# A change to a kernel

A Trainium2 kernel in Tile for eight cores. Each change is traced through the code before it is run; then its result is given, and at the end why.

## The inputs

From the reference program:

~~~python
kernel_name = 'mk_hybrid_d1_jaxref_r8_50ffb7'
~~~

The reference program's inputs, by name, type and shape, before any split over the cores:

~~~text
L0_attn_a_x: bfloat16 [16, 256, 128]
L0_attn_a_Wq: bfloat16 [128, 128]
L0_attn_a_Wk: bfloat16 [128, 128]
L0_attn_a_Wv: bfloat16 [128, 128]
L0_attn_a_Wo: bfloat16 [128, 128]
L0_attn_a_bo: bfloat16 [128]
L0_attn_a_rel_emb: bfloat16 [32, 16]
L0_attn_b_Wq: bfloat16 [128, 1024]
L0_attn_b_Wkv: bfloat16 [128, 2048]
L0_attn_b_Wout: bfloat16 [1024, 128]
L0_attn_b_bout: bfloat16 [128]
L0_ffn_gate_w: bfloat16 [16, 128]
L0_ffn_Wg: bfloat16 [16, 256, 128]
L0_ffn_Wu: bfloat16 [16, 256, 128]
L0_ffn_Wd: bfloat16 [16, 128, 256]
L0_ffn_Ws_g: bfloat16 [256, 128]
L0_ffn_Ws_u: bfloat16 [256, 128]
L0_ffn_Ws_d: bfloat16 [128, 256]
~~~

## The kernel

This version passes the check below.

~~~python
import math
from contextlib import nullcontext
import ml_dtypes
import numpy as np
import concourse.bass as bass
from concourse import mybir
from concourse.ap import AP
F32 = mybir.dt.float32
BF = mybir.dt.bfloat16
FH = mybir.dt.float16
FR = mybir.dt.float32r
U32 = mybir.dt.uint32
ACTF = mybir.ActivationFunctionType
OP = mybir.AluOpType
AX = mybir.AxisListType
PSUM = bass.MemoryType.PSUM
NEG = -1.0e30
def input_shard_spec():
    return {"L0_attn_a_x": (("core_a", "core_b", "hbm"), None, None)}
def _const_arrays():
    cols = {}
    parts = []
    pos = 0
    def put(name, a):
        nonlocal pos
        full = np.zeros((128, a.shape[1]), np.float32)
        full[: a.shape[0]] = a
        cols[name] = (pos, a.shape[1])
        parts.append(full)
        pos += a.shape[1]
    put("ident", np.eye(128, dtype=np.float32))
    put("rev", np.eye(128, dtype=np.float32)[::-1])
    split = pos
    p = np.arange(128)
    put("triu", (p[:, None] <= p[None, :]).astype(np.float32))
    e = np.arange(16)
    put("wmask", np.tile((e[None, None, :] == 4 * np.arange(4)[None, :, None] + (p // 32)[:, None, None]).reshape(128, 64), (1, 1)).astype(np.float32))
    put("slot", np.tile(np.repeat(np.arange(1, 33, dtype=np.float32), 16)[None, :], (128, 1)))
    pair = (p % 32) // 2
    inv = 1.0 / 10000.0 ** (np.arange(0, 32, 2, dtype=np.float64) / 32)
    ang = np.arange(256)[None, :] * inv[pair][:, None]
    put("cos", np.cos(ang))
    put("sin", np.sin(ang) * np.where(p % 2 == 0, -1.0, 1.0)[:, None])
    n = np.arange(384) - 127
    nn = np.maximum(n, 1).astype(np.float32)
    large = 16 + (np.log(nn / np.float32(16)).astype(np.float32) / np.float32(math.log(8.0)) * np.float32(16)).astype(np.int32)
    bucket = np.where(n < 16, np.maximum(n, 0), np.minimum(large, 31))
    oh = np.zeros((33, 384), np.float32)
    for m in range(384):
        if n[m] >= 0:
            oh[bucket[m], m] = 1.0
        else:
            oh[32, m] = NEG
    return np.concatenate(parts, axis=1).astype(ml_dtypes.bfloat16), cols, split, oh.astype(ml_dtypes.bfloat16)
def chain(*gens):
    for g in gens:
        yield from g
def drive(*streams):
    todo = [[t, n, g] for n, (t, g) in enumerate(streams)]
    while todo:
        cur = min(todo, key=lambda e: (e[0], e[1]))
        try:
            cur[0] += next(cur[2])
        except StopIteration:
            todo.remove(cur)
class Gen:
    def __init__(self, tc, ins, outs, pools):
        self.tc, self.nc, self.ins, self.outs = tc, tc.nc, ins, outs
        self.per, self.wk, self.sm, self.ps2, self.ps1, ps0 = pools
        bank = ps0.tile([128, 512], F32, name="bank")
        self.misc = [bank[:, 128 * b : 128 * b + 128] for b in range(2)]
    def mm(self, *a, **k):
        self.last_mm = self.nc.tensor.matmul(*a, **k).ins
        return self.last_mm
    def cst(self, name, rows=128):
        o, w = self.cols[name]
        return self.ct[0:rows, o : o + w]
    def setup(self):
        nc, per, ins = self.nc, self.per, self.ins
        arr, self.cols, cut, buck = _const_arrays()
        xb = per.tile([128, 4, 128], BF, name="xb")
        xs = ins["L0_attn_a_x"][:].rearrange("b (s p) d -> p b s d", p=128)
        self.ct = per.tile([128, arr.shape[1]], BF, name="ct")
        tab = nc.inline_tensor(arr, name="cst_tab")
        btab = nc.inline_tensor(buck, name="cst_bucket")
        bk = per.tile([33, 384], BF, name="bk")
        rel = per.tile([33, 16], BF, name="rel")
        nc.vector.memset(rel[:], 1.0)
        wa = per.tile([128, 4, 128], BF, name="wa")
        self.wa = wa
        nc.sync.dma_start(out=bk[:], in_=btab[:])
        nc.scalar.dma_start(out=rel[0:32, :], in_=ins["L0_attn_a_rel_emb"][:])
        nc.sync.dma_start(out=xb[:, 0:2, :], in_=xs[:, 0])
        nc.sync.dma_start(out=xb[:, 2:4, :], in_=xs[:, 1])
        nc.scalar.dma_start(out=self.ct[:, 0:cut], in_=tab[:, 0:cut])
        nc.scalar.dma_start(out=wa[:, 1, :], in_=ins["L0_attn_a_Wk"][:])
        nc.scalar.dma_start(out=wa[:, 0, :], in_=ins["L0_attn_a_Wq"][:])
        nc.scalar.dma_start(out=wa[:, 2, :], in_=ins["L0_attn_a_Wv"][:])
        self.xb = xb
        self.x = [per.tile([128, 2, 128], F32, name=f"x{b}") for b in range(2)]
        self.den = per.tile([128, 136], F32, name="den")
        self.ones = per.tile([128, 128], BF, name="ones")
        nc.vector.memset(self.ones[:], 1.0)
        self.warm = per.tile([128, 512], BF, name="warm")
        nc.vector.memset(self.warm[:], 1.0)
        self.mhalf = per.tile([128, 2], F32, name="mhalf")
        nc.vector.memset(self.mhalf[:], -0.5)
        self.onesf = per.tile([32, 128], F32, name="onesf")
        nc.vector.memset(self.onesf[:], 1.0)
        self.va = []
        for b in range(2):
            v = per.tile([128, 2, 16, 18], FH, name=f"va{b}")
            nc.vector.memset(v[:], 1.0)
            self.va.append(v)
        self.wkm = per.tile([128, 4, 128], BF, name="wkm")
        nc.vector.memset(self.wkm[:], 0.0)
        for k in range(4):
            nc.vector.tensor_copy(
                self.wkm[:, k].rearrange("p (g k e) -> p g k e", g=4, k=4)[:, :, k, :],
                wa[:, 1, :].rearrange("p (g k e) -> p g k e", g=4, k=4)[:, :, k, :],
            )
        pt = self.ps1.tile([128, 512], F32, name="pj")
        self.mm(pt[0:16, 0:384], lhsT=rel[:], rhs=bk[:], start=True, stop=True)
        tb = per.tile([16, 384], BF, name="tb")
        nc.scalar.copy(tb[:], pt[0:16, 0:384])
        junk = self.ps1.tile([128, 512], F32, name="pj")
        for _ in range(8):
            self.mm(junk[:], lhsT=self.ones[:], rhs=self.warm[:], start=True, stop=True)
        scr = nc.dram_tensor("toeplitz", [16, 384], BF)
        nc.sync.dma_start(out=scr[:], in_=tb[:])
        self.tp = per.tile([128, 16, 256], BF, name="tp")
        for k in range(4):
            nc.sync.dma_start(out=self.tp[:, k:16:4, :], in_=AP(scr, 384 * k, [[1, 128], [384 * 4, 4], [1, 256]]))
        nc.sync.dma_start(out=wa[:, 3, :], in_=ins["L0_attn_a_Wo"][:])
        bias = per.tile([1, 2, 128], BF, name="bias")
        nc.sync.dma_start(out=bias[:, 0, :], in_=ins["L0_attn_a_bo"][:].rearrange("(o d) -> o d", o=1))
        nc.sync.dma_start(out=bias[:, 1, :], in_=ins["L0_attn_b_bout"][:].rearrange("(o d) -> o d", o=1))
        self.bias = bias
        def transposed(name, src, rows, cols):
            t = per.tile([128, cols // 128, rows], BF, name=name)
            nc.sync.dma_start_transpose(out=t[:], in_=src)
            return t
        nc.sync.dma_start(out=self.ct[:, cut:], in_=tab[:, cut:])
        self.gwT = transposed("gwT", ins["L0_ffn_gate_w"][:], 16, 128)
        self.wsg = transposed("wsg", ins["L0_ffn_Ws_g"][:], 256, 128)
        self.wsu = transposed("wsu", ins["L0_ffn_Ws_u"][:], 256, 128)
        self.wg = transposed("wg", ins["L0_ffn_Wg"][:].rearrange("e f d -> (e f) d"), 4096, 128)
        self.wu = transposed("wu", ins["L0_ffn_Wu"][:].rearrange("e f d -> (e f) d"), 4096, 128)
        self.wsd = transposed("wsd", ins["L0_ffn_Ws_d"][:], 128, 256)
        self.wd = transposed("wd", ins["L0_ffn_Wd"][:].rearrange("e d f -> (e d) f"), 2048, 256)
        wq = per.tile([128, 1024], BF, name="wq")
        nc.sync.dma_start(out=wq[:], in_=ins["L0_attn_b_Wq"][:])
        wkv = per.tile([128, 2048], BF, name="wkv")
        nc.sync.dma_start(out=wkv[:], in_=ins["L0_attn_b_Wkv"][:])
        self.wo = per.tile([128, 8, 128], BF, name="wo")
        nc.sync.dma_start(out=self.wo[:], in_=ins["L0_attn_b_Wout"][:].rearrange("(c p) d -> p c d", p=128))
        self.wqk = (wq, wkv)
        self.wv = wkv
    def consts_a(self):
        nc, per = self.nc, self.per
        self.identf = per.tile([128, 128], F32, name="identf")
        nc.vector.tensor_copy(self.identf[:], self.cst("ident"))
    def consts_late(self):
        nc, per = self.nc, self.per
        self.woa = per.tile([128, 128], F32, name="woa")
        nc.gpsimd.tensor_copy(self.woa[:], self.wa[:, 3, :])
        self.identh = per.tile([128, 128], FH, name="identh")
        nc.gpsimd.tensor_copy(self.identh[:], self.cst("ident"))
        self.gwf = per.tile([128, 16], F32, name="gwf")
        self.mean = per.tile([128, 128], BF, name="mean")
        nc.gpsimd.memset(self.mean[:], 1.0 / 128)
    def gate_weights(self):
        nc = self.nc
        with self.tc.issue_after(self.mark):
            pt = self.ps1.tile([128, 512], F32, name="pj")
            self.mm(pt[:, 0:16], lhsT=self.mean[:], rhs=self.gwT[:, 0, :], start=True, stop=True)
        nc.vector.tensor_tensor(self.gwf[:], self.gwT[:, 0, :], pt[:, 0:16], OP.subtract)
    def rope_weights(self):
        nc, per = self.nc, self.per
        self.wrot = per.tile([128, 2, 3, 512], BF, name="wrot")
        with self.tc.issue_after(self.rs_mark):
            self.rope_copies()
    def rope_copies(self):
        nc = self.nc
        for i, w in enumerate(self.wqk):
            w4 = w[:, 0:1024].rearrange("p (h v r two) -> p h v r two", h=16, v=2, two=2)
            o = self.wrot[:, i].rearrange("p v (h r two) -> p v h r two", h=16, two=2)
            nc.gpsimd.tensor_copy(o[:, 0], w4[:, :, 0])
            nc.gpsimd.tensor_copy(o[:, 1, :, :, 0], w4[:, :, 0, :, 1])
            nc.gpsimd.tensor_copy(o[:, 1, :, :, 1], w4[:, :, 0, :, 0])
            nc.gpsimd.tensor_copy(o[:, 2], w4[:, :, 1])
    def load_x(self, b):
        self.nc.vector.tensor_copy(self.x[b][:], self.xb[:, 2 * b : 2 * b + 2, :])
    def stats(self, b, mult=1.0):
        nc, sm = self.nc, self.sm
        x = self.x[b]
        st = sm.tile([128, 2, 6], F32, name="st")
        mv = sm.tile([128, 2, 2], F32, name="mv")
        for s in range(2):
            d = nc.vector.bn_stats(out=st[:, s, :], in_=x[:, s, :])
        for s in range(2):
            d = nc.vector.bn_aggr(out=mv[:, s, :], in_=st[:, s, :])
        ve = sm.tile([128, 2], F32, name="ve")
        nc.vector.tensor_scalar(ve[:], mv[:, :, 1], scalar1=1e-5, scalar2=mult, op0=OP.add, op1=OP.mult)
        rs = sm.tile([128, 2], F32, name="rs")
        d = nc.gpsimd.tensor_tensor(rs[:], ve[:], self.mhalf[:], OP.pow)
        return mv, rs
    def norm(self, b, dtype, mult=1.0, eng=None, st=None):
        nc, wk = self.nc, self.wk
        x = self.x[b]
        mv, rs = st or self.stats(b, mult)
        xn = wk.tile([128, 2, 128], dtype, name="xn" if dtype == F32 else "xnh")
        for s in range(2):
            (eng or nc.vector).tensor_scalar(xn[:, s, :], x[:, s, :], scalar1=mv[:, s, 0:1], scalar2=rs[:, s : s + 1], op0=OP.subtract, op1=OP.mult)
        return xn
    def flip(self, xn):
        pt = self.ps1.tile([128, 512], F32, name="pj")
        for s in range(2):
            self.nc.tensor.transpose(pt[:, s * 128 : s * 128 + 128], in_=xn[:, s, :], identity=self.identf[:])
        return pt[:, 0:256]
    def transpose_to(self, dst, srcs, copy, dtype=BF):
        pt = self.ps1.tile([128, 1024], dtype, name="pj")
        n = len(srcs) * 128
        for i, s in enumerate(srcs):
            self.nc.tensor.transpose(pt[:, i * 128 : i * 128 + 128], in_=s, identity=self.identh[:] if dtype == FH else self.cst("ident"))
        copy(dst, pt[:, 0:n])
    def row_max_neg(self, mx):
        nc = self.nc
        nm = self.sm.tile([128, 2, 16], BF, name="nm")
        nc.vector.tensor_scalar(nm[:], mx[:], scalar1=-1.0, scalar2=None, op0=OP.mult)
        pt = self.ps1.tile([128, 1024], BF, name="pj")
        for qt in range(2):
            nc.tensor.transpose(pt[0:16, qt * 128 : qt * 128 + 128], in_=nm[:, qt, :], identity=self.cst("ident"))
        o = self.wk.tile([128, 256], BF, name="nmT")
        nc.vector.memset(o[:], 0.0)
        nc.vector.tensor_copy(o[0:16, :], pt[0:16, 0:256])
        return o
    def pick(self, h):
        return self.cst("ident")[:, h : h + 1].to_broadcast([128, 128])
    def check(self, flag):
        nc, sm = self.nc, self.sm
        cl = self.wk.tile([128, 136], F32, name="cl", tag="den")
        nc.vector.tensor_scalar(cl[:, 0:64], self.den[:, 0:64], scalar1=1e-25, scalar2=1e3, op0=OP.max, op1=OP.min)
        nc.vector.tensor_scalar(cl[:, 64:136], self.den[:, 64:136], scalar1=1e-25, scalar2=1e25, op0=OP.max, op1=OP.min)
        nc.vector.tensor_tensor(cl[:], cl[:], self.den[:], OP.not_equal)
        bad = sm.tile([128, 1], BF, name="bad")
        nc.vector.tensor_reduce(out=bad[:], in_=cl[:], axis=AX.X, op=OP.max)
        pt = self.ps1.tile([128, 512], F32, name="pj")
        self.mm(pt[0:1, 0:1], lhsT=bad[:], rhs=self.ones[:, 0:1], start=True, stop=True)
        nc.vector.tensor_copy(flag, pt[0:1, 0:1])
    def bias_a(self, sc, h0, mark=None):
        nc = self.nc
        rev = self.cst("rev")
        with self.tc.issue_after(mark) if mark else nullcontext():
            for gg in range(2):
                h = h0 + 4 * gg
                self.mm(sc[:, gg, 0:256], lhsT=rev, rhs=self.tp[:, h, :], start=True, stop=False, skip_group_check=True)
                self.mm(sc[:, gg, 256:384], lhsT=rev, rhs=self.tp[:, h, 0:128], start=False, stop=False, skip_group_check=True)
    def attn_a(self, b, safe):
        nc, wk, sm = self.nc, self.wk, self.sm
        x, va = self.x[b], self.va[b]
        xT = self.flip(self.norm(b, F32, mult=8 ** 0.5))
        hi = wk.tile([128, 256], BF, name="hi")
        lo = wk.tile([128, 256], BF, name="lo")
        nc.scalar.copy(hi[:], xT)
        nc.vector.tensor_tensor(lo[:], xT, hi[:], OP.subtract)
        hl = (hi, lo)
        yield 3.5
        pq = self.ps1.tile([128, 512], F32, name="pj")
        for k in range(2):
            self.mm(pq[:, 0:256], lhsT=self.wa[:, 0, :], rhs=hl[k][:], start=k == 0, stop=k == 1)
        qT = wk.tile([128, 256], FR, name="qT")
        nc.vector.tensor_copy(qT[:], pq[:, 0:256])
        pk = self.ps2.tile([128, 4, 256], F32, name="sc")
        for t in range(4):
            for k in range(2):
                last = self.mm(pk[:, t, :], lhsT=self.wkm[:, t, :], rhs=hl[k][:], start=k == 0, stop=k == 1)
        self.mark = last
        pv = self.ps1.tile([128, 512], F32, name="pj")
        for s in range(2):
            for kk in range(2):
                self.mm(pv[:, s * 128 : s * 128 + 128], lhsT=hl[kk][:, s * 128 : s * 128 + 128], rhs=self.wa[:, 2, :], start=kk == 0, stop=kk == 1)
        pv4 = pv[:, 0:256].rearrange("p (s h e) -> p s h e", s=2, h=16)
        nc.scalar.activation(va[:, :, :, 0:8], pv4, ACTF.Copy, scale=8 ** 0.25)
        nc.vector.scalar_tensor_tensor(out=va[:, :, :, 8:16], in0=pv4, scalar=8 ** 0.25, in1=va[:, :, :, 0:8], op0=OP.mult, op1=OP.subtract)
        km = wk.tile([128, 4, 256], FR, name="km")
        for half in range(2):
            nc.scalar.copy(km[:, 2 * half : 2 * half + 2], pk[:, 2 * half : 2 * half + 2])
        yield 2.0
        rev = self.cst("rev")
        nmT = None
        if safe:
            mx = sm.tile([128, 2, 16], F32, name="mx")
            for qt in range(2):
                nk = 128 * (qt + 1)
                for k in range(4):
                    for gp in range(2):
                        sc = self.ps2.tile([128, 2, 512], F32, name="sc")
                        for gg in range(2):
                            g = 2 * gp + gg
                            h = 4 * g + k
                            for kt in range(qt + 1):
                                o = (qt - kt) * 128
                                self.mm(sc[:, gg, kt * 128 : kt * 128 + 128], lhsT=self.tp[:, h, o : o + 128], rhs=rev, start=True, stop=False, skip_group_check=True)
                                self.mm(sc[:, gg, kt * 128 : kt * 128 + 128], lhsT=qT[32 * g : 32 * g + 32, qt * 128 : qt * 128 + 128], rhs=km[32 * g : 32 * g + 32, k, kt * 128 : kt * 128 + 128], start=False, stop=True, skip_group_check=True)
                        h0 = 8 * gp + k
                        nc.vector.tensor_reduce(out=mx[:, qt, h0 : h0 + 5 : 4], in_=sc[:, :, 0:nk], axis=AX.X, op=OP.max)
            nmT = self.row_max_neg(mx)
        pT = wk.tile([128, 16, 384], FH, name="pTa", tag="pT")
        av = []
        def weigh(k, gp):
            if not av:
                av.extend(self.ps1.tile([128, 512], F32, name="pj") for _ in range(2))
            for h in (8 * gp + k, 8 * gp + k + 4):
                for qt in range(2):
                    for kt in range(qt + 1):
                        o = qt * 128 if kt == 0 else 256
                        self.mm(av[qt][:, h * 18 : h * 18 + 17], lhsT=pT[:, h, o : o + 128], rhs=va[:, kt, h, 0:17], start=kt == 0, stop=kt == qt, skip_group_check=True)
        for k in range(4):
            for gp in range(2):
                sc = self.ps2.tile([128, 2, 512], F32, name="sc")
                h0 = 8 * gp + k
                if k == 0:
                    self.bias_a(sc, h0, self.mark)
                else:
                    self.bias_a(sc, h0)
                for gg in range(2):
                    h = h0 + 4 * gg
                    if safe:
                        self.mm(sc[:, gg, 0:256], lhsT=self.pick(h), rhs=nmT[:], start=False, stop=False, skip_group_check=True)
                        self.mm(sc[:, gg, 256:384], lhsT=self.pick(h), rhs=nmT[:, 128:256], start=False, stop=False, skip_group_check=True)
                for kt in range(2):
                    for gg in range(2):
                        r = 32 * (2 * gp + gg)
                        o = sc[:, gg, 0:256] if kt == 0 else sc[:, gg, 256:384]
                        last = self.mm(o, lhsT=km[r : r + 32, k, kt * 128 : kt * 128 + 128], rhs=qT[r : r + 32, kt * 128 : 256], start=False, stop=kt == 1, skip_group_check=True)
                nc.scalar.activation(pT[:, h0 : h0 + 5 : 4, :], sc[:, :, 0:384], ACTF.Exp)
                self.mark = last
                if (k, gp) != (0, 0):
                    weigh(k if gp else k - 1, 1 - gp)
                yield 0.9
        rl = self.den[:, b * 32 : b * 32 + 32].rearrange("p (q h o) -> p q h o", q=2, o=1)
        at = wk.tile([128, 2, 128], F32, name="at")
        weigh(3, 1)
        for qt in range(2):
            av4 = av[qt][:, 0:288].rearrange("p (h e) -> p h e", e=18)
            nc.vector.reciprocal(rl[:, qt], av4[:, :, 16:17])
            a4 = at[:, qt].rearrange("p (h e) -> p h e", e=8)
            nc.vector.tensor_reduce(out=a4, in_=av4[:, :, 0:16].rearrange("p h (k e) -> p h e k", k=2), axis=AX.X, op=OP.add)
            nc.vector.tensor_tensor(a4, a4, rl[:, qt].to_broadcast([128, 16, 8]), OP.mult)
            yield 0.9
        aTp = self.flip(at)
        aT = wk.tile([128, 256], F32, name="aT")
        nc.scalar.copy(aT[:], aTp)
        po = self.ps1.tile([128, 512], F32, name="pj")
        for s in range(2):
            self.mm(po[:, s * 128 : s * 128 + 128], lhsT=aT[:, s * 128 : s * 128 + 128], rhs=self.woa[:], start=True, stop=False)
            self.mm(po[:, s * 128 : s * 128 + 128], lhsT=self.ones[0:1, :], rhs=self.bias[:, 0, :], start=False, stop=True)
        nc.vector.tensor_tensor(x[:].rearrange("p s d -> p (s d)"), x[:].rearrange("p s d -> p (s d)"), po[:, 0:256], OP.add)
        yield 1.5
    def attn_b(self, b, safe, after=None):
        nc, wk, sm = self.nc, self.wk, self.sm
        x = self.x[b]
        xn = self.norm(b, FH)
        xt = wk.tile([128, 256], FH, name="xt")
        self.transpose_to(xt[:], [xn[:, s, :] for s in range(2)], nc.vector.tensor_copy, FH)
        yield 3.0
        o, _ = self.cols["cos"]
        cs = self.ct[:, o : o + 512]
        rot = wk.tile([128, 4, 2, 256], FH, name="rot")
        pas = wk.tile([128, 4, 2, 256], FH, name="pas")
        vb = wk.tile([128, 2, 1024], FH, name="vb")
        pT = wk.tile([128, 16, 512], BF, name="pTb", tag="pT")
        att = wk.tile([128, 2, 1024], FH, name="att")
        aT = wk.tile([128, 8, 256], FH, name="aTb", tag="att")
        rl = self.den[:, 64 + b * 32 : 96 + b * 32].rearrange("p (q h o) -> p q h o", q=2, o=1)
        def keys(t):
            sc = self.ps2.tile([128, 2, 512], F32, name="sc")
            for i in range(2):
                for v in range(2):
                    self.mm(sc[:, i, v * 256 : v * 256 + 256], lhsT=self.wrot[:, i, v, t * 128 : t * 128 + 128], rhs=xt[:], start=True, stop=True)
            pp = self.ps1.tile([128, 512], F32, name="pj")
            for i in range(2):
                self.mm(pp[:, i * 256 : i * 256 + 256], lhsT=self.wrot[:, i, 2, t * 128 : t * 128 + 128], rhs=xt[:], start=True, stop=True)
            tmp = wk.tile([128, 2, 512], FH, name="tmp")
            nc.vector.tensor_tensor(tmp[:], sc[:], cs.unsqueeze(1).to_broadcast([128, 2, 512]), OP.mult)
            (nc.vector if t == 0 else nc.gpsimd).tensor_tensor(rot[:, t, :, :], tmp[:, :, 0:256], tmp[:, :, 256:512], OP.add)
            nc.scalar.copy(pas[:, t].rearrange("p i q -> p (i q)"), pp[:])
        def scores(t):
            scs = [self.ps2.tile([128, 2, 512], F32, name="sc") for _ in range(2)]
            for kt in range(2):
                for i, src in enumerate((pas, rot)):
                    for hh in range(4):
                        r = 32 * hh
                        self.mm(scs[hh // 2][:, hh % 2, kt * 256 : kt * 256 + 256], lhsT=src[r : r + 32, t, 1, kt * 128 : kt * 128 + 128], rhs=src[r : r + 32, t, 0, :], start=i == 0, stop=i == 1 and not safe, skip_group_check=True)
            for j, sc in enumerate(scs):
                hp = 2 * t + j
                if safe:
                    for kt in range(2):
                        for hh in range(2):
                            self.mm(sc[:, hh, kt * 256 : kt * 256 + 256], lhsT=self.pick(2 * hp + hh), rhs=nmT[:], start=False, stop=True, skip_group_check=True)
                nc.scalar.activation(pT[:, 2 * hp : 2 * hp + 2, :], sc[:], ACTF.Exp, scale=0.125)
        def values(c):
            for s in range(2):
                pv = self.ps1.tile([128, 512], F32, name="pj")
                self.mm(pv[:], lhsT=xt[:, s * 128 : s * 128 + 128], rhs=self.wv[:, 1024 + c * 512 : 1536 + c * 512], start=True, stop=True)
                (nc.scalar.copy if s == 0 else nc.vector.tensor_copy)(vb[:, s, c * 512 : c * 512 + 512], pv[:])
        def weigh(qt, c):
            av = self.ps1.tile([128, 512], F32, name="pj")
            for hh in range(8):
                h = 8 * c + hh
                for kt in range(2):
                    self.mm(av[:, hh * 64 : hh * 64 + 64], lhsT=pT[:, h, kt * 256 + qt * 128 : kt * 256 + qt * 128 + 128], rhs=vb[:, kt, h * 64 : h * 64 + 64], start=kt == 0, stop=kt == 1, skip_group_check=True)
            nc.vector.tensor_tensor(att[:, qt, c * 512 : c * 512 + 512].rearrange("p (h e) -> p h e", e=64), av[:].rearrange("p (h e) -> p h e", e=64), rl[:, qt, 8 * c : 8 * c + 8, :].to_broadcast([128, 8, 64]), OP.mult)
        def sums(c):
            lp = self.misc[b][:, 100:116]
            for qt in range(2):
                for hh in range(8):
                    for kt in range(2):
                        self.mm(lp[:, qt * 8 + hh : qt * 8 + hh + 1], lhsT=pT[:, 8 * c + hh, kt * 256 + qt * 128 : kt * 256 + qt * 128 + 128], rhs=self.ones[:, 0:1], start=kt == 0, stop=kt == 1, skip_group_check=True)
            nc.vector.reciprocal(rl[:, :, 8 * c : 8 * c + 8, 0], lp[:, 0:16].rearrange("p (q h) -> p q h", q=2))
        def turn(qt, c):
            self.transpose_to(aT[:, 4 * c : 4 * c + 4, qt * 128 : qt * 128 + 128], [att[:, qt, (4 * c + i) * 128 : (4 * c + i) * 128 + 128] for i in range(4)], nc.scalar.copy, FH)
        nmT = None
        if safe:
            for t in range(4):
                keys(t)
            mx = sm.tile([128, 2, 16], F32, name="mx")
            for qt in range(2):
                for hp in range(8):
                    sc = self.ps2.tile([128, 2, 512], F32, name="sc")
                    for hh in range(2):
                        h = 2 * hp + hh
                        t, r = h // 4, 32 * (h % 4)
                        for i, src in enumerate((rot, pas)):
                            self.mm(sc[:, hh, 0:256], lhsT=src[r : r + 32, t, 0, qt * 128 : qt * 128 + 128], rhs=src[r : r + 32, t, 1, :], start=i == 0, stop=i == 1, skip_group_check=True)
                    nc.vector.tensor_reduce(out=mx[:, qt, 2 * hp : 2 * hp + 2], in_=sc[:, :, 0:256], axis=AX.X, op=OP.max)
            nmT = self.row_max_neg(mx)
        else:
            keys(0)
            yield 1.7
        for t in range(4):
            if t < 3 and not safe:
                keys(t + 1)
                yield 0.4
            scores(t)
            yield 0.9
            if t < 2:
                values(t)
            yield 0.9
            if t == 2:
                sums(0)
                weigh(0, 0)
                yield 0.3
                weigh(1, 0)
                yield 0.3
            if t == 3:
                turn(0, 0)
                turn(1, 0)
        sums(1)
        if after:
            after()
        yield 0.8
        for qt in range(2):
            weigh(qt, 1)
            yield 0.8
            turn(qt, 1)
            yield 0.5
        po = self.ps1.tile([128, 2, 128], F32, name="pj")
        for s in range(2):
            for h in range(2):
                self.mm(po[64 * h : 64 * h + 64, s, :], lhsT=self.identf[:, s:128:2], rhs=x[:, h, :], start=True, stop=False, skip_group_check=True, tile_position=(0, 64 * h))
            for c in range(8):
                self.mm(po[:, s, :], lhsT=aT[:, c, s:256:2], rhs=self.wo[:, c, :], start=False, stop=False, skip_group_check=True)
            self.mm(po[:, s, :], lhsT=self.ones[0:1, :], rhs=self.bias[:, 1, :], start=False, stop=True, skip_group_check=True)
        nc.vector.tensor_copy(x[:], po[:])
        yield 1.5
    def front(self, b, n, safe):
        nc, wk, sm = self.nc, self.wk, self.sm
        x = self.x[b]
        pt = self.flip(x)
        xtf = wk.tile([128, 256], F32, name="xtf")
        nc.scalar.copy(xtf[:], pt)
        mv, rs = self.stats(b)
        pl = self.misc[b]
        for s in range(2):
            self.mm(pl[:, s * 16 : s * 16 + 16], lhsT=xtf[:, s * 128 : s * 128 + 128], rhs=self.gwf[:], start=True, stop=True)
        lg = pl[:, 0:32].rearrange("p (s e) -> p s e", s=2)
        xn = self.norm(b, FH, st=(mv, rs), eng=nc.gpsimd)
        if b == 0:
            self.ex = sm.tile([128, 2, 2, 16], F32, name="ex")
            self.xn = [None, None]
        ex = self.ex[:, :, b]
        self.xn[b] = xn
        k = 128 + 4 * n + b
        if safe:
            mx = sm.tile([128, 2, 1], F32, name="lmx")
            nc.vector.tensor_reduce(out=mx[:, :, 0], in_=lg, axis=AX.X, op=OP.max)
            nc.vector.tensor_tensor(ex, lg, mx[:].to_broadcast([128, 2, 16]), OP.subtract)
            lg = ex
        for s in range(2):
            nc.scalar.activation(ex[:, s], lg[:, s], ACTF.Exp, scale=rs[:, s : s + 1], accum_out=self.den[:, k + 2 * s : k + 2 * s + 1])
        yield 3.0
    def route(self, n, after=None):
        nc, wk, sm = self.nc, self.wk, self.sm
        k = 128 + 4 * n
        rsu = sm.tile([128, 4, 1], F32, name="rsu")
        nc.vector.reciprocal(rsu[:, :, 0], self.den[:, k : k + 4])
        pr = sm.tile([128, 2, 32], F32, name="pr")
        nc.vector.tensor_tensor(pr[:].rearrange("p s (b e) -> p (s b) e", b=2), self.ex[:].rearrange("p s b e -> p (s b) e"), rsu[:].to_broadcast([128, 4, 16]), OP.mult)
        prh = sm.tile([128, 2, 32], FH, name="prh")
        self.rs_mark = nc.gpsimd.tensor_copy(prh[:], pr[:]).ins
        if after:
            after()
        pt = self.ps1.tile([128, 512], F32, name="pj")
        for s in range(2):
            nc.tensor.transpose(pt[0:32, s * 128 : s * 128 + 128], in_=pr[:, s, :], identity=self.identf[:])
        vals = sm.tile([32, 32], F32, name="vals")
        cur = pt[0:32, 0:256]
        for r in range(4):
            v8 = vals[:, 8 * r : 8 * r + 8]
            nc.vector.max(out=v8, in_=cur)
            if r < 3:
                nxt = wk.tile([32, 256], F32, name=f"tk{r}", tag="tk")
                nc.vector.match_replace(out=nxt[:], in_to_replace=v8, in_values=cur, imm_value=-1.0)
                cur = nxt[:]
        dg = sm.tile([32, 32], F32, name="dg")
        nc.vector.tensor_scalar(dg[:], self.identf[0:32, 0:32], scalar1=vals[:, 31:32], scalar2=None, op0=OP.mult)
        pm = self.misc[0][:, 32:64]
        self.mm(pm, lhsT=self.onesf[:], rhs=dg[:], start=True, stop=True)
        ms = sm.tile([128, 2, 32], BF, name="ms")
        nc.vector.tensor_tensor(ms[:], pr[:], pm.unsqueeze(1).to_broadcast([128, 2, 32]), OP.is_ge)
        pp = self.misc[1][:, 32:96]
        self.mm(pp[:, 0:32], lhsT=self.cst("triu"), rhs=ms[:, 0, :], start=True, stop=True)
        self.mm(pp[:, 32:64], lhsT=self.ones[:], rhs=ms[:, 0, :], start=True, stop=False)
        self.mm(pp[:, 32:64], lhsT=self.cst("triu"), rhs=ms[:, 1, :], start=False, stop=True)
        ps = sm.tile([128, 2, 32], BF, name="ps")
        nc.vector.tensor_tensor(ps[:], pp.rearrange("p (s e) -> p s e", s=2), ms[:], OP.mult)
        self.ps, self.prh = ps, prh
    def expert(self, b, out=None):
        nc, wk, sm = self.nc, self.wk, self.sm
        x, xn = self.x[b], self.xn[b]
        ps, prh = self.ps[:, :, 16 * b : 16 * b + 16], self.prh[:, :, 16 * b : 16 * b + 16]
        xt = wk.tile([128, 256], FH, name="xt")
        self.transpose_to(xt[:], [xn[:, s, :] for s in range(2)], nc.scalar.copy, FH)
        oh = wk.tile([128, 2, 32, 16], BF, name="oh")
        sl = self.cst("slot").rearrange("p (c e) -> p c e", e=16)
        for s in range(2):
            d = nc.vector.tensor_tensor(oh[:, s], ps[:, s, :].unsqueeze(1).to_broadcast([128, 32, 16]), sl, OP.is_equal)
        pg = self.ps1.tile([128, 512], F32, name="pj")
        for s in range(2):
            self.mm(pg[:], lhsT=xn[:, s, :], rhs=oh[:, s].rearrange("p c e -> p (c e)"), start=s == 0, stop=s == 1)
        xg = wk.tile([128, 16, 32], FH, name="xg")
        nc.scalar.copy(xg[:], pg[:].rearrange("p (c e) -> p e c", e=16))
        pw = self.misc[b][:, 96:100]
        for g in range(4):
            for s in range(2):
                for j in range(4):
                    e = 4 * g + j
                    self.mm(pw[32 * j : 32 * j + 32, g : g + 1], lhsT=oh[:, s, :, e], rhs=prh[:, s, e : e + 1], start=s == 0, stop=s == 1, skip_group_check=True, tile_position=(0, 32 * j))
        iw = sm.tile([128, 4], F32, name="iw")
        nc.vector.tensor_copy(iw[:], pw[:, 0:4])
        yield 2.0
        def pair(ws, rhs_of, n_e, name):
            a = self.ps1.tile([128, 512], F32, name="pj")
            u = self.ps1.tile([128, 512], F32, name="pj")
            for o, w in ((a, ws[0]), (u, ws[1])):
                for col, lhs, rhs, wd in rhs_of(w):
                    self.mm(o[:, col : col + wd], lhsT=lhs, rhs=rhs, start=True, stop=True)
            gl = wk.tile([128, 512], FH, name="gl")
            nc.scalar.activation(gl[:], a[:], ACTF.Gelu)
            return gl, u
        hs = wk.tile([128, 512], FH, name="hs")
        gl, u = pair((self.wsg, self.wsu), lambda w: [(f * 256, w[:, 0, f * 128 : f * 128 + 128], xt[:], 256) for f in range(2)], 0, "s")
        nc.vector.tensor_tensor(hs[:], gl[:], u[:], OP.mult)
        hT = wk.tile([128, 2, 512], FH, name="hT")
        for c in range(2):
            gl, u = pair((self.wg, self.wu), lambda w: [((e % 8) * 64 + f * 32, w[:, 0, e * 256 + f * 128 : e * 256 + f * 128 + 128], xg[:, e, :], 32) for e in range(8 * c, 8 * c + 8) for f in range(2)], 8, "r")
            nc.vector.tensor_tensor(hT[:, c, :], gl[:], u[:], OP.mult)
            if c == 0:
                ohT = wk.tile([128, 2, 4, 128], BF, name="ohT")
                pt = self.ps1.tile([128, 2, 4, 128], BF, name="pj")
                for s in range(2):
                    for g in range(4):
                        for j in range(4):
                            nc.tensor.transpose(pt[32 * j : 32 * j + 32, s, g, :], in_=oh[:, s, :, 4 * g + j], identity=self.cst("ident"), tile_position=(0, 32 * j))
                nc.scalar.copy(ohT[:], pt[:])
        yield 4.5
        eo = wk.tile([128, 4, 128], FH, name="eo")
        for c in range(2):
            pe = self.ps1.tile([128, 2, 128], F32, name="pj")
            for gi in range(2):
                g = 2 * c + gi
                for f in range(2):
                    for j in range(4):
                        e = 4 * g + j
                        o = (e % 8) * 64 + f * 32
                        self.mm(pe[32 * j : 32 * j + 32, gi, :], lhsT=hT[:, c, o : o + 32], rhs=self.wd[:, f, e * 128 : e * 128 + 128], start=f == 0, stop=f == 1, skip_group_check=True, tile_position=(0, 32 * j))
            nc.vector.tensor_tensor(eo[:, 2 * c : 2 * c + 2, :], pe[:], iw[:, 2 * c : 2 * c + 2].unsqueeze(2).to_broadcast([128, 2, 128]), OP.mult)
        yield 2.0
        py = self.ps1.tile([128, 512], F32, name="pj")
        for s in range(2):
            o = py[:, s * 128 : s * 128 + 128]
            for f in range(2):
                self.mm(o, lhsT=hs[:, f * 256 + s * 128 : f * 256 + s * 128 + 128], rhs=self.wsd[:, f, :], start=f == 0, stop=False)
            for g in range(4):
                self.mm(o, lhsT=ohT[:, s, g, :], rhs=eo[:, g, :], start=False, stop=g == 3)
        dst = x[:].rearrange("p s d -> p (s d)") if out is None else out
        nc.vector.tensor_tensor(dst, x[:].rearrange("p s d -> p (s d)"), py[:, 0:256], OP.add)
        yield 1.5
def kernel(tc, ins, outs):
    nc = tc.nc
    with (
        tc.tile_pool(name="per", bufs=1) as per,
        tc.tile_pool(name="wk", bufs=2) as wk,
        tc.tile_pool(name="sm", bufs=4) as sm,
        tc.tile_pool(name="ps2", bufs=2, space=PSUM) as ps2,
        tc.tile_pool(name="ps1", bufs=3, space=PSUM) as ps1,
        tc.tile_pool(name="ps0", bufs=1, space=PSUM) as ps0,
    ):
        g = Gen(tc, ins, outs, (per, wk, sm, ps2, ps1, ps0))
        mine = [per.tile([128, 256], BF, name=f"mine{b}") for b in range(2)]
        every = [per.tile([128, 8, 256], BF, name=f"every{b}") for b in range(2)]
        flag = per.tile([1, 1], mybir.dt.int32, name="flag")
        groups = [list(range(8))]
        o = outs[0][:].rearrange("(r b) (p s) d -> b p r (s d)", r=8, s=2)
        def gather(b):
            with tc.collective(replica_groups=groups, shared_outs=[every[b][:]], sems=1) as cc:
                (recv,) = cc.sems
                cc.remote_dma_broadcast_einops(every[b][:], mine[b][:], remote_sem=recv, repeat="R p f -> S p R f")
                cc.wait_inc(recv, 16, acquire=[every[b][:]])
            for k in range(2):
                (nc.sync, nc.scalar)[k].dma_start(out=o[b][:, 4 * k : 4 * k + 4], in_=every[b][:, 4 * k : 4 * k + 4])
        def pre(b):
            yield from g.attn_a(b, False)
            if b == 0:
                g.gate_weights()
            yield from g.front(b, 0, False)
        def mid(b):
            yield from g.expert(b)
            yield from g.attn_b(b, False, after=ready)
            yield from g.front(b, 1, False)
        seen = []
        def ready():
            seen.append(1)
            if len(seen) == 3:
                g.check(flag[:])
        with tc.manual_schedule(engines={mybir.EngineType.SP}):
            g.setup()
            g.consts_a()
            g.load_x(0)
            g.load_x(1)
            g.consts_late()
            drive((0.0, pre(0)), (4.0, pre(1)))
            g.route(0)
            g.rope_weights()
            drive((0.0, mid(0)), (4.0, mid(1)))
            g.route(1, after=ready)
            drive((0.0, g.expert(0, mine[0][:])), (4.0, g.expert(1, mine[1][:])))
        bad = nc.values_load(flag[:], min_val=0, max_val=128)
        with tc.If(bad != 0):
            g.load_x(0)
            g.load_x(1)
            drive((0.0, chain(g.attn_a(0, True), g.attn_a(1, True), g.front(0, 0, True), g.front(1, 0, True))))
            g.route(0)
            drive((0.0, chain(g.expert(0), g.expert(1), g.attn_b(0, True), g.attn_b(1, True), g.front(0, 1, True), g.front(1, 1, True))))
            g.route(1)
            drive((0.0, chain(g.expert(0, mine[0][:]), g.expert(1, mine[1][:]))))
        gather(0)
        gather(1)
~~~

## The check

Each version is built for the chip and then run in the instruction-level simulator with its race detector on. The run must end, and the outputs must be finite and agree with the reference within bounds. A version can fail by a data race, a semaphore race, a deadlock, NaN or inf, wrong values, a read of memory that it has not written, or a refusal by the build. The simulator fills memory that was never written with NaN and refuses most reads of bytes that still belong to an earlier tile. Tile gives a tile its slot at its first write; tiles of one tag take their slots in the order in which the code first writes them, while other ready work may be reordered; a deadlock over slots is found when the kernel is built.

## Change 1, to the kernel above

~~~diff
--- before.py
+++ after.py
@@ -384,7 +384,7 @@
                 self.mm(pp[:, i * 256 : i * 256 + 256], lhsT=self.wrot[:, i, 2, t * 128 : t * 128 + 128], rhs=xt[:], start=True, stop=True)
             tmp = wk.tile([128, 2, 512], FH, name="tmp")
             nc.vector.tensor_tensor(tmp[:], sc[:], cs.unsqueeze(1).to_broadcast([128, 2, 512]), OP.mult)
-            (nc.vector if t == 0 else nc.gpsimd).tensor_tensor(rot[:, t, :, :], tmp[:, :, 0:256], tmp[:, :, 256:512], OP.add)
+            nc.vector.tensor_tensor(rot[:, t, :, :], tmp[:, :, 0:256], tmp[:, :, 256:512], OP.add)
             nc.scalar.copy(pas[:, t].rearrange("p i q -> p (i q)"), pp[:])
         def scores(t):
             scs = [self.ps2.tile([128, 2, 512], F32, name="sc") for _ in range(2)]
@@ -645,7 +645,7 @@
             seen.append(1)
             if len(seen) == 3:
                 g.check(flag[:])
-        with tc.manual_schedule(engines={mybir.EngineType.SP}):
+        with tc.manual_schedule(engines={mybir.EngineType.SP, mybir.EngineType.Activation}):
             g.setup()
             g.consts_a()
             g.load_x(0)
~~~

### Trace

1. The hunks.
- Hunk 1, in `keys(t)`: the add into `rot[:, t, :, :]` from the two halves of `tmp` runs on the Vector engine for every `t`, where t = 1, 2, 3 used GpSimd. Tiles, shapes and dtypes are unchanged.
- Hunk 2: `manual_schedule` covers `EngineType.Activation` as well as SP, so ACT instructions and ACT-issued DMAs inside the block follow code order. Affected indirectly: tags `pj` (3 slots), `sc` (2), `att` and `pT` (2).

2. Hunk 1, legality. `rot` and `tmp` are FH SBUF tiles. Both inputs start at partition 0, so the Trainium skill's warning about Vector inputs starting in different quadrants does not apply. t = 0 computes the same expression. It is an elementwise fp16 add of two values, not a reduction. `tmp` is written by the preceding Vector `tensor_tensor`; that same-engine read-after-write still needs a wait, which Tile generates from the tile access. Hunk 1 closes.

3. Hunk 2. Can an ACT instruction at position p need a slot whose release depends on an ACT instruction after p? Data dependencies point backwards in code, so only slots can form a cycle. The tiles to examine are those that live across a `yield`.

4. Setup. ACT code order is the DMAs for `rel`, `ct[:, 0:cut]` and three `wa` parts, then `nc.scalar.copy(tb...)`. That copy needs `rel` and `bk`; `bk` comes from SP and precedes the copy. Nothing there waits on a later ACT instruction.

5. `pre`, tag `pj`. Stream 0 runs at 0, 3.5, 5.5, 6.4 and so on; stream 1 at 4.0, 7.5, 9.5, 10.4. Stream 0's `weigh` at 6.4 takes two `pj` slots for `av` until the `qt` reads at 12.7 and 13.6. Stream 1's `pq` and `pv` at 7.5 cycle through the third. At 10.4 stream 1's `av[0]` takes the third slot and `av[1]` has none. Does this stall ACT?

6. ACT work from 10.4 to 13.6 is only `nc.scalar.activation(pT..., ACTF.Exp)`: stream 0 (3,0) at 10.9 and (3,1) at 11.8, stream 1 (1,0), (1,1), (2,0). Each reads `sc` and writes `pT`; none reads `av`. Each `sc` is freed by its own exp, in the same order as `sc` slots are given. `pT` has one slot per stream. PE is not in the manual set, so stream 0's `weigh(3,1)` can pass the blocked `av[1]` matmuls. The reads of `av[0]` then free a slot for stream 1. At 14.5 `flip(at)` has the other freed slot, so `nc.scalar.copy(aT[:], aTp)` is served. Afterwards stream 1 holds two slots while `po`, `gate_weights` and `front` cycle through one; each is read within its segment.

7. `mid`, expert. `pair` holds `a` and `u`; `Gelu` and the multiply free them before the next pair. The `ohT` copy also follows its transposes. No `pj` crosses a yield.

8. `mid`, tag `att`: `att` and `aTb` share two slots, so stream 0 owns both. Stream 0 runs `weigh(0,0)` at 21.3, `turn(0,0)` at 23.7, `turn(0,1)` at 25.3, `weigh(1,1)` at 25.8, `turn(1,1)` at 26.6, `po` at 27.1. Stream 1 is four later: `weigh(0,0)` 25.3, `weigh(1,0)` 25.6, `scores(3)` 25.9, `turn(0,0)` 27.7.

9. Stream 1's `att` write at 25.3 waits for stream 0's `turn(1,1)` transposes, holding two `pj`. Does an ACT instruction that needs it come first in order? Between lie stream 0's `turn(0,1)` copy, the `scores(3)` exps, which need `sc` and `pT` only, then stream 0's `turn(1,1)` copy, which uses the third `pj` after `weigh(1,1)` frees it. The blocked write is on Vector, which is not manual, so stream 0's Vector work can pass. Stream 1's first `turn` copy, at 27.7, follows stream 0's `po` at 27.1, whose matmuls free `aTb`. The order suits, by 0.6 units.

10. Other `wk` tags: `xt`, `xnh`, `rot`, `pas`, `vb`, `pT` have at most one live tile per stream; the expert's `xt` and `xn` are read before their successors are written. `issue_after` marks name earlier instructions. The safe branch and `gather` lie outside the manual block. Values and semaphores are derived from the same dataflow.

11. Forecast: a pass. The riskiest place is ACT order around the shared `att` slots; it is closed by stream 0's `po` segment preceding stream 1's `turn(0, 0)` in `drive`. The remaining risk is a slot cycle found at build.

Verdict before the run: it passes the check (chance of passing: 87 in 100).

### Result

The version passed the check.

## Why change 1 passed

A near version deadlocked:

~~~text
concourse.bass_interp.DeadlockException: Deadlock detected!
Tile pj_413 (needed by I-415, InstMatmult from kernel.py::73) is waiting for a slot of tag 'pj' (without tag= or offset=, a tile's tag is its name) of pool 'ps1' (bufs=3); all of that tag's slots are held by pj_295, pj_296, pj_412.
If the tiles on a line above must be live at the same time, raise bufs= for their tag or give some of them another tag.
Core 0, ins I-416, InstMatmult from kernel.py::73 deadlocked waiting for instruction I-415, InstMatmult from kernel.py::73 to start in instruction I-416
[cut]
~~~

From that version to this one:

~~~diff
--- before.py
+++ after.py
@@ -385,5 +385,5 @@
             tmp = wk.tile([128, 2, 512], FH, name="tmp")
             nc.vector.tensor_tensor(tmp[:], sc[:], cs.unsqueeze(1).to_broadcast([128, 2, 512]), OP.mult)
-            (nc.vector if t == 0 else nc.gpsimd).tensor_tensor(rot[:, t, :, :], tmp[:, :, 0:256], tmp[:, :, 256:512], OP.add)
+            nc.vector.tensor_tensor(rot[:, t, :, :], tmp[:, :, 0:256], tmp[:, :, 256:512], OP.add)
             nc.scalar.copy(pas[:, t].rearrange("p i q -> p (i q)"), pp[:])
         def scores(t):
@@ -646,5 +646,5 @@
             if len(seen) == 3:
                 g.check(flag[:])
-        with tc.manual_schedule(engines={mybir.EngineType.SP, mybir.EngineType.PE}):
+        with tc.manual_schedule(engines={mybir.EngineType.SP, mybir.EngineType.Activation}):
             g.setup()
             g.consts_a()
~~~

The place that could most easily have broken is the PSUM tag `pj`, with three slots, while both `attn_a` streams hold `av`. By the yields, stream 0's first `weigh` takes two slots at 6.4 and its last matmuls come at 12.7. Stream 1 starts its own pair at 10.4, when one slot is left.

`manual_schedule(engines={mybir.EngineType.SP, mybir.EngineType.Activation})` keeps this right because it leaves PE reorderable: stream 0's remaining `weigh` matmuls can pass stream 1's blocked one, finish, and let Vector read `av` and free its slots. The ACT instructions held in code order meanwhile are exps that need `sc` and `pT`, not `pj`.

The near version lists `PE` instead. Its message has pj_413 waiting for a slot held by pj_295, pj_296 and pj_412, and I-416 waiting for I-415 to start. Counting tiles and instructions in code order from a first `weigh` at pj_295 reaches the other stream's pair at exactly pj_412 and pj_413, so the first two are stream 0's `av` and the last two stream 1's, and I-415 is the first write of stream 1's `av[1]`. With PE in code order, the matmuls that would finish stream 0's pair stand behind I-415. The rule comes from the code and the message. The near version lacks hunk 1, but that line runs only in `attn_b`, later in code than the `pj` tiles named, and plays no part.

On a chip. No chip run of this version is shown, and a pass in the simulator leaves that open.

The trace in hindsight. The forecast was right. Step 6 decided it: "PE is not in the manual set, so stream 0's `weigh(3,1)` can pass the blocked `av[1]` matmuls". The near version's message shows that hazard.

Step 6's list is short: "ACT work from 10.4 to 13.6 is only" omits stream 1's (0,1) exp at 10.4. It also reads only `sc`, so the conclusion stands.

Step 11 named "ACT order around the shared `att` slots" as the riskiest place; the deadlock shown is over `pj`, which steps 5 and 6 had treated. The times in steps 5, 8 and 9 recount correctly, 0.6 included.

The pass settles the slot-cycle doubt at build. An `att` cycle under PE order was not run.

To carry over. When an engine is added to `manual_schedule` over interleaved streams, list the instructions on that engine that stand between a tile's blocked first write and the release of the slots it needs. The order is a hazard if the releasing work sits behind the blocked instruction on that same engine.
